# A change to a kernel

A Trainium2 kernel in raw Bass. Each change is traced through the code before it is run; then its result is given, and at the end why.

## The inputs

The reference program's inputs, by name, type and shape:

~~~text
x: float32 [8, 128, 512]
ctx_4096: float32 [8, 128, 512]
mask_BxSxS2_bk0: bool [8, 128, 128]
L0_attn_Wqkv: float32 [512, 384]
L0_attn_bqkv: float32 [384]
L0_attn_Wo: float32 [128, 512]
L0_attn_bo: float32 [512]
L0_xattn_position_bias: float32 [32, 128, 128]
L0_xattn_ln_weight: float32 [512]
L0_xattn_w_q: float32 [4096, 512]
L0_xattn_w_k: float32 [4096, 512]
L0_xattn_w_v: float32 [4096, 512]
L0_xattn_w_out: float32 [512, 4096]
L0_ffn_base_W: float32 [512, 512]
L0_ffn_router_W: float32 [8, 512]
L0_ffn_lora_A: float32 [8, 512, 16]
L0_ffn_lora_B: float32 [8, 16, 512]
~~~

## The kernel

This version passes the check below. Parts that the changes do not touch are left out, as marked.

~~~python
from contextlib import ExitStack
import concourse.bass as bass
from concourse import mybir
ALU = mybir.AluOpType
ACT = mybir.ActivationFunctionType
AX = mybir.AxisListType
F32 = mybir.dt.float32
F32R = mybir.dt.float32r
P = 128
B = 8
C = 512
KC = C // P
T = B * P
HEADS = 32
PAIR = 2
GROUPS = HEADS // PAIR
# ... lines 17 to 26 stand in the diff
SCORE_SCALE = float(P) ** -0.5
LORA_SCALE = 32 / 16
SLOTS = 7
A11_AT, S_C, S_D, A_LAST = slice(0, 1), slice(1, 3), slice(3, 5), slice(5, 7)
PIECE = PAIR * C
QKA, WV, WO, QKB = range(4)
Q_COLS, K_COLS = slice(0, C), slice(C, 2 * C)
# ... lines 34 to 40 left out
def decoder_kernel(nc, x, ctx_t, mask, w_qkv, b_qkv, w_o, b_o, ln_w, pos_bias, weights, w_base, w_routed, w_lora_b,
                   out):
    with ExitStack() as ctx:
        base = [-(-nc.sbuf_base // 64) * 64]
        def region(size):
            at = base[0]
            base[0] += -(-size // 32) * 32
            return at
        def put(name, at, shape, dt=F32):
            return nc.alloc_sbuf_tensor_at(name, shape, dt, offset=at)
# ... lines 51 to 55 left out
        def sem(name):
            return ctx.enter_context(nc.semaphore(name))
        KB = 1024
        acc = sb("acc", [P, B, C])
        ctx_at, x_at = region(56 * KB), region(56 * KB)
# ... lines 61 to 63 left out
        for name, at in (("ctx", ctx_at), ("x", x_at)):
# ... lines 65 to 75 left out
        rows = put("rows", rows_at, [P, B, C])
        xt = [put("xt_hi", x_at, [P, KC, T], F32R), put("xt_lo", x_at + 16 * KB, [P, KC, T], F32R)]
# ... lines 78 to 88 left out
        mask_raw = put("mask_raw", rows_at + 14 * KB, [P, B, P], mask.dtype)
        kt, qt = st
        v = put("v", turn_at, [P, PAIR, B, P])
        wo = [put("wo_hi", w_at + 14 * KB, [P, PAIR, C], F32R), put("wo_lo", w_at + 18 * KB, [P, PAIR, C], F32R)]
        wo_last = [put("wo_last_hi", w_at, [P, PAIR, C], F32R), put("wo_last_lo", w_at + 4 * KB, [P, PAIR, C], F32R)]
        raw_o = raw[1][:, :, :].rearrange("p a n -> p (a n)")
        probs = [put(f"probs{j + 1}", ctx_at + 4 * KB * j, [P, B, P]) for j in range(PAIR)]
        first_probs = [put(f"first_probs{j + 1}", w_at + 14 * KB + 4 * KB * j, [P, B, P]) for j in range(PAIR)]
        probs_t = [put("probs_t1", ctx_at + 8 * KB, [P, 4, B, QUAD]), put("probs_t2", w_at + 22 * KB, [P, 4, B, QUAD])]
        by_block = [t[:, :, :].rearrange("p b n -> p (b n)").rearrange("p (c b q) -> p c b q", c=4, b=B)
# ... lines 99 to 109 stand in the diff
        ident = sb("ident", [P, P])
        earlier = sb("earlier", [P, NE, NE])
        minus_half = sb("minus_half", [P, 2, HALF])
        stats = sb("stats", [P, B, 6])
        mean_var = sb("mean_var", [P, B, 2])
        spread = sb("spread", [P, 2, B])
        rstd = sb("rstd", [P, 2, B])
# ... lines 117 to 125 left out
        logits = sb("logits", [P, B, NE])
        gates = sb("gates", [P, B, NE])
        rank = sb("rank", [P, B, NE])
        top = sb("top", [P, B])
        top_sum = sb("top_sum", [P, B])
        assert base[0] <= nc.sbuf_usable_end
        beats, ties = (probs_t[0][:, n, :, :].rearrange("p b (e j) -> p (b e) j", j=NE) for n in (0, 1))
# ... lines 133 to 151 stand in the diff
        small_loaded = sem("small_loaded")
        b_o_loaded = sem("b_o_loaded")
        ctx_loaded = [sem(f"ctx_loaded{s}") for s in range(4)]
        raw_loaded = [sem(f"raw_loaded{p}") for p in range(2)]
        mask_loaded = sem("mask_loaded")
        bias_loaded = sem("bias_loaded")
        ffn_loaded = sem("ffn_loaded")
# ... lines 159 to 175 left out
        rows_ready = sem("rows_ready")
        rows_ready_v = sem("rows_ready_v")
        rows_t_done = sem("rows_t_done")
        xt_hi_ready = sem("xt_hi_ready")
        xt_lo_ready = sem("xt_lo_ready")
# ... lines 181 to 218 left out
        probs_t1_copied = sem("probs_t1_copied")
# ... lines 220 to 223 left out
        out_added = sem("out_added")
        ffn_hi_ready = sem("ffn_hi_ready")
        ffn_lo_ready = sem("ffn_lo_ready")
        routed_done = sem("routed_done")
# ... lines 228 to 238 stand in the diff
        def spans(layer, i):
            return 2 * layer + i + 2
        def cols(i, n=P):
            return slice(n * i, n * (i + 1))
# ... lines 243 to 246 left out
        def _(sp):
            for b in range(HALF):
                sp.dma_start(acc[:, b, :], x[:, b, :]).then_inc(x_loaded[b], 16)
            sp.dma_start(raw_a[:, QKV_COLS], w_qkv).then_inc(raw_qkv_loaded, 16)
            for b in range(HALF, B):
                sp.dma_start(acc[:, b, :], x[:, b, :]).then_inc(x_loaded[b], 16)
# ... lines 253 to 261 left out
            def fetch_out(g):
                for i in range(PAIR):
                    sp.dma_start(raw_o[:, cols(i, C)], weights[g, WO, :, cols(i, C)]).then_inc(raw_loaded[1], 16)
            def fetch_ctx(n, slot, k, j):
                sp.dma_start(tok_raw[OF_CTX][:, slot, :, :],
                             ctx_t[:, 2 * k:2 * k + 2, cols(j, BANK)]).then_inc(ctx_loaded[n], 16)
# ... lines 268 to 302 left out
            sp.wait_ge(rows_t_done, 4 * KC)
# ... lines 304 to 325 left out
            def load_keys(g, j):
                sp.wait_ge(scores_done, 2 * PAIR * (g - 1) + 2 * j + 4)
                sp.dma_start(kt[:, j, :, :].rearrange("p j n -> p (j n)"),
                             keys[g, :, cols(j, T)]).then_inc(k_loaded[j], 16)
# ... lines 330 to 362 left out
            store_blocks(0, 1)
            load_probs_t(0, 1)
            fetch_queries(2)
            next_out(1)
# ... lines 367 to 378 stand in the diff
                load_values(g)
                load_keys(g + 1, 1)
                store_blocks(g, 0)
                load_probs_t(g, 0)
# ... lines 383 to 398 left out
            for b in range(B):
                sp.wait_ge(result_ready, b + 1)
                sp.dma_start(out[:, b, :], acc[:, b, :]).then_inc(stored, 16)
            sp.wait_ge(stored, 16 * B)
        @block.gpsimd
        def _(pool):
# ... lines 405 to 413 left out
            pool.affine_select(out=earlier[:, :, :], in_=earlier[:, :, :], compare_op=ALU.is_gt, fill=0.0, base=0,
                               pattern=[[1, NE], [-1, NE]], channel_multiplier=0).then_inc(consts_ready, 1)
# ... lines 416 to 421 left out
            def root(layer, h, count):
                n = 2 if layer == 1 else 1
                pool.wait_ge(spread_ready, count)
# ... lines 425 to 434 left out
            def sum_weights(p, m, free=None):
# ... lines 436 to 440 left out
                pool.tensor_tensor(s[:, 1, :], a21, a22, ALU.add).then_inc(w_made[p], 1)
                pool.wait_ge(w_made[p], 4 * m + 1)
                pool.tensor_tensor(s[:, 2, :], s[:, 1, :], a11, ALU.subtract).then_inc(w_made[p], 1)
# ... lines 444 to 446 left out
                pool.tensor_tensor(s[:, 3, :], a12, s[:, 2, :], ALU.subtract).then_inc(w_made[p], 1)
                pool.tensor_tensor(s[:, 4, :], a11, a21, ALU.subtract).then_inc(w_made[p], 1)
# ... lines 449 to 453 left out
            def add_mask(g, j):
# ... lines 455 to 457 left out
                pool.tensor_tensor(bias_mask[j][:, :, :], mask_add[:, :, :],
                                   bias[:, j, :].unsqueeze(1).to_broadcast([P, B, P]),
                                   ALU.add).then_inc(bias_mask_ready, 1)
            def low_out(g, to=wo):
                pool.wait_ge(wo_hi_ready, g + 1)
                pool.tensor_tensor(to[1][:, :, :].rearrange("p j n -> p (j n)"), raw_o,
                                   to[0][:, :, :].rearrange("p j n -> p (j n)").bitcast(F32),
                                   ALU.subtract).then_inc(wo_lo_ready, 1)
# ... lines 466 to 468 left out
            pool.wait_ge(xt_hi_ready, KC + 1)
            sum_weights(0, 0)
            pool.wait_ge(w_o_hi_ready, 1)
            pool.tensor_tensor(wq[1][:, OUT_COLS], raw_a[:, OUT_COLS], wq[0][:, OUT_COLS].bitcast(F32),
                               ALU.subtract).then_inc(w_o_lo_ready, 1)
# ... lines 474 to 489 left out
            def normalise_probs(g, j, last=False, of=probs):
                for i in range(2):
# ... lines 492 to 495 left out
                    elif not isinstance(s, int) or s:
                        pool.wait_ge(blocks_turned, 2 * s - 1 + i)
                    pool.tensor_tensor(weighed[i][:, :, :], of[j][:, half(i), :],
                                       row_scale[:, j, half(i)].unsqueeze(2).to_broadcast([P, HALF, P]),
                                       ALU.mult).then_inc(probs_ready, 1)
            add_mask(1, 0)
            normalise_probs(0, 0, of=first_probs)
            sum_for_queries(1)
            normalise_probs(0, 1, of=first_probs)
            add_mask(1, 1)
# ... lines 506 to 512 stand in the diff
                if not last:
                    sum_for_queries(g + 1)
                if then is not None:
                    then()
                normalise_probs(g, 0, last)
                if last:
                    low_out(g, wo_last)
                normalise_probs(g, 1, last)
                if not last:
# ... lines 522 to 530 left out
            root(2, slice(2, HALF), 7)
            root(2, half(1), 8)
        @block.tensor
        def _(pe):
            def three_pass(out_ap, pairs, start=True, stop=True, again=False):
                n = len(pairs) * 3
                k = 0
                for lhs, rhs in pairs:
                    for a, b in ((0, 0), (0, 1), (1, 0)):
                        ins = pe.matmul(out_ap, lhs[a], rhs[b], start=start and k == 0, stop=stop and k == n - 1,
# ... lines 541 to 571 stand in the diff
                    ins.then_inc(rows_t_done, 1)
            def turn_first_rows():
                for k in range(2):
                    pe.wait_ge(rows_ready, k + 1)
                    for c in range(KC):
                        for b in (2 * k, 2 * k + 1):
                            ins = pe.transpose(ROWS_T[0][c][:, cols(b)], rows[:, b, cols(c)], ident[:, :])
                        if k == 1:
                            ins.then_inc(rows_t_done, 1)
            def follow_rows(out_ap, lhs, i):
                for c in range(KC):
                    pe.wait_ge(xt_lo_ready, KC * i + c + 1)
# ... lines 584 to 611 left out
            def weigh_values(s, values_of, turned_probs, halves=(0, 1)):
                for i in halves:
                    pe.wait_ge((probs_t0_copied, probs_t1_copied)[i], s + 1)
# ... lines 615 to 621 left out
            def own_out(i):
                pe.wait_ge(ot_lo_ready, i + 1)
                pe.wait_ge(w_o_lo_ready, 1)
                for b in range(HALF * i, HALF * (i + 1)):
                    if i:
                        pe.wait_ge(out_added, b - HALF + 1)
                    elif b == len(SC):
                        pe.wait_ge(values_copied, 2)
                    three_pass(OWN_OUT[b][:, :], [([s[:, cols(b)] for s in ot0], w_o_s)]).then_inc(out_done, 1)
            def project(n, p, m, of, slots=range(SLOTS), odd=False, same=False, follow=None):
                y, other = (QK[1], QK[0]) if odd else (QK[0], QK[1])
                for s in slots:
# ... lines 634 to 648 left out
                    three_pass(to[:, :],
                               [([h[:, s, cols(k)] for h in w[p]], [h[:, s, k, :] for h in tok[of]])
                                for k in range(2)], start=s in (0, 1, 5), again=True).then_inc(product_done, 1)
            def project_ctx(n, slots=range(SLOTS), **kw):
                project(n, n % 2, n // 2, OF_CTX, slots, odd=n % 2 == 1, **kw)
            def head_scores(g, j, banks=SC):
                s = PAIR * g + j + 1
                if j == 0 and (not isinstance(g, int) or g):
                    pe.wait_ge(out_added, B * g - 2)
# ... lines 658 to 662 left out
            def weigh_head_values(g, j, halves=(0, 1), last=False):
                s = PAIR * g + j + 1
                banks = VO if last and j else TO
                pe.wait_ge(v_loaded, 64 * g + 64)
                if not last:
                    pe.wait_ge(probs_t_loaded[j], 64 * g + 64)
                if banks is TO:
                    pe.wait_ge(ot_lo_ready, 2 * s)
                if j == 0:
                    pe.wait_ge(out_added, B * g + HALF)
                for i in halves:
                    if last:
                        pe.wait_ge((probs_t0_copied, probs_t1_copied)[i], 1 + j + 1)
                    if banks is VO:
                        pe.wait_ge(out_added, B * g + 6 + i + 1)
                    for t in range(HALF):
                        b = HALF * i + t
                        ins = pe.matmul(banks[i][:, cols(t)], v[:, j, b, :], probs_t[j][:, :, b, :], start=True, stop=True)
                    ins.then_inc(pv_done, 1)
            def turn_last_probs(j):
                for i in range(2):
                    pe.wait_ge(probs_ready, 2 * (HEADS - 1 + j) + i + 1)
                    if j:
                        pe.wait_ge((probs_t0_copied, probs_t1_copied)[i], 2)
# ... lines 687 to 689 left out
            def project_out(g, some=range(B)):
                pe.wait_ge(wo_lo_ready, g + 1)
                for b in some:
                    if b == 0:
                        pe.wait_ge(ot_lo_ready, 2 + 2 * PAIR * g + 3)
                        pe.wait_ge(out_added, B * (g + 1))
# ... lines 696 to 699 left out
                    elif b >= 6:
                        pe.wait_ge(out_added, B * (g + 1) + b - 5)
# ... lines 702 to 710 left out
            pe.wait_ge(xt_lo_ready, 2 * KC)
# ... lines 712 to 773 left out
            pair(GROUPS - 1, last=True)
            def last_out():
                g = GROUPS - 1
                def part(b, j):
                    return three_pass(LAST_OUT[b][:, :], [([s[:, j, cols(b)] for s in ot], [s[:, j, :] for s in wo_last])],
# ... lines 779 to 794 stand in the diff
                    part(b, 0)
# ... lines 796 to 847 stand in the diff
                for c in range(KC):
                    act.wait_ge(rows_t_done, 2 * KC * layer + KC * i + c + 1)
                    act.activation(xt[0][:, c, cols(i, BANK)], ROWS_T[layer][c][:, :], ACT.Copy,
                                   scale=1.0).then_inc(xt_hi_ready, 1)
            def take_rows(i):
                for c in range(KC):
                    act.wait_ge(rows_t_done, 2 * KC + KC * i + c + 1)
                    slot = ((0, 5), (6, 3))[i][c // 2]
                    act.activation(tok_raw[OF_X][:, slot, c % 2, :], ROWS_T[1][c][:, :], ACT.Copy,
                                   scale=ln_w_cols[:, c:c + 1]).then_inc(x_rows_copied, 1)
            def normalise(layer, i, some, last=True, ready=None):
                act.wait_ge(rstd_ready, ready or spans(layer, i))
                for b in some:
                    scale = rstd_rms[:, b:b + 1] if layer == 1 else rstd[:, 0, b:b + 1]
                    ins = act.activation(rows[:, b, :], acc[:, b, :], ACT.Identity, scale=scale, bias=shift[:, b:b + 1])
                if last:
                    ins.then_inc(rows_ready, 1)
# ... lines 865 to 871 left out
            def copy_probs_t(s, to):
                act.wait_ge(probs_turned, 2 * s + 1)
                act.copy(to[:, half(0), :], tiles(TO[0])).then_inc(probs_t0_copied, 1)
            def split_out(s, to, halves=(0, 1), banks=TO):
                for i in halves:
                    act.wait_ge(pv_done, 2 * s + i + 1)
                    act.copy(to(i), banks[i][:, :]).then_inc(ot_hi_ready, 1)
            def split_head_out(g, j, banks=TO):
                split_out(PAIR * g + j + 1, lambda i: ot[0][:, j, cols(i, BANK)], banks=banks)
# ... lines 881 to 888 left out
            def ctx_high(slot):
# ... lines 890 to 894 left out
                act.copy(tok[OF_CTX][0][:, slot, :, :], tok_raw[OF_CTX][:, slot, :, :]).then_inc(ctx_hi_ready, 1)
            def x_high(slot):
# ... lines 897 to 900 left out
                act.copy(tok[OF_X][0][:, slot, :, :], tok_raw[OF_X][:, slot, :, :]).then_inc(x_hi_ready, 1)
            def high(p, m, part, free=None):
# ... lines 903 to 908 left out
                at = (A11_AT, S_C, S_D, A_LAST)[part]
                of = (raw[p][:, 0:1, :], w_sum[p][:, S_C, :], w_sum[p][:, S_D, :], last_raw[p])[part]
                act.copy(w[p][0][:, at, :], of).then_inc(w_hi_ready[p], 1)
            def take(n, which, to, odd=False):
# ... lines 913 to 916 left out
                act.copy(to[:, i, j, :], (y, other, y, y)[which][:, :]).then_inc(act_took, 1)
            act.wait_ge(raw_qkv_loaded, 16)
            for part in range(3):
                act.copy(w_qkv_s[0][:, :, cols(part)], raw_qkv_s[:, :, cols(part)]).then_inc(w_qkv_hi_ready, 1)
# ... lines 921 to 925 left out
            act.copy(wq[0][:, OUT_COLS], raw_a[:, OUT_COLS]).then_inc(w_o_hi_ready, 1)
# ... lines 927 to 930 left out
            act.wait_ge(rows_t_done, 2 * KC)
# ... lines 932 to 1012 left out
            def high_out(g, to=wo):
                act.wait_ge(raw_loaded[1], 32 * (GROUPS + g + 1))
                act.copy(to[0][:, :, :].rearrange("p j n -> p (j n)"), raw_o).then_inc(wo_hi_ready, 1)
# ... lines 1016 to 1031 left out
            def pair(g, then=None, first=False, last=False):
# ... lines 1033 to 1049 left out
                for i in range(2):
                    exponentials(PAIR * g + 2, 1, probs[1], i)
                if not last:
                    high_for_queries(g + 1, (2, 3))
                if last:
                    act.wait_ge(product_done, SLOTS * (FIRST + GROUPS))
                    high_out(g, wo_last)
                    copy_last_probs(0)
                else:
                    act.wait_ge(out_done, B * (g + 1))
                    high_out(g)
# ... lines 1061 to 1068 stand in the diff
                act.copy(probs_t[j][:, :, half(0), :].rearrange("p a b q -> p b a q"),
                         QK[0][:, :].rearrange("p (b a q) -> p b a q", b=HALF, a=4)).then_inc(probs_t0_copied, 1)
            pair(1, first=True)
            for g in range(2, 2 + FFN_PARTS):
                pair(g, lambda: high_ffn(g - 2))
            with act.Fori(2 + FFN_PARTS, GROUPS - 1) as g:
                pair(g)
            pair(GROUPS - 1, last=True)
# ... lines 1077 to 1097 stand in the diff
                dve.wait_ge(out_done, B * n + b + 1)
                of = (banks or OUT)[b]
                dve.tensor_tensor(acc[:, b, :], of[:, :], acc[:, b, :], ALU.add).then_inc(out_added, 1)
            def row_stats(layer, b):
                if layer == 0:
                    dve.wait_ge(x_loaded[b], 16)
                else:
                    dve.wait_ge(out_added, (0, 0, B * GROUPS)[layer] + b + 1)
                dve.bn_stats(stats[:, b, :], acc[:, b, :]).then_inc(stats_step, 1)
# ... lines 1107 to 1111 left out
            def spreads(layer, h):
                var = mean_var[:, h, 1]
                dve.wait_ge(stats_step, B * layer + h.stop)
# ... lines 1115 to 1125 left out
            def normalise(h, count, signal=rows_ready):
                dve.wait_ge(rstd_ready, count)
                for b in range(h.start, h.stop):
                    ins = dve.tensor_scalar(rows[:, b, :], acc[:, b, :], mean_var[:, b, 0:1], rstd[:, 0, b:b + 1],
                                            ALU.subtract, ALU.mult)
                ins.then_inc(signal, 1)
            def add_normalised(i):
                h = half(i)
                dve.wait_ge(rstd_ready, spans(1, i))
                dve.tensor_scalar(gain[:, h], rstd[:, 0, h], 1.0, None, ALU.add)
                dve.tensor_tensor(offset[:, h], neg_mean[:, h], rstd[:, 0, h], ALU.mult).then_inc(norm_step, 1)
                dve.wait_ge(norm_step, i + 1)
                dve.wait_ge(rows_ready, spans(1, i))
# ... lines 1139 to 1142 left out
            def split_rows(layer, i, chunks=range(KC)):
                of_layer = {0: 0, 2: 1}[layer]
                for c in chunks:
                    dve.wait_ge(xt_hi_ready, 2 * KC * of_layer + KC * i + c + 1)
                    of, hi = ROWS_T[layer][c][:, :], xt[0][:, c, cols(i, BANK)].bitcast(F32)
                    dve.tensor_tensor(xt[1][:, c, cols(i, BANK)], of, hi, ALU.subtract).then_inc(xt_lo_ready, 1)
            def take_scores(g, j, i, banks=SC, to=probs):
# ... lines 1150 to 1155 left out
                dve.tensor_tensor(to[j][:, half(i), :], tiles(banks[i]), bias_mask[j][:, half(i), :],
                                  ALU.add).then_inc(scores_biased, 1)
# ... lines 1158 to 1161 left out
            def own_probs(i):
# ... lines 1163 to 1165 left out
                dve.tensor_tensor(probs0[:, half(i), :], probs0[:, half(i), :],
                                  inv[:, 0, half(i)].unsqueeze(2).to_broadcast([P, HALF, P]),
                                  ALU.mult).then_inc(probs_ready, 1)
            def row_scales(g, j, i):
# ... lines 1170 to 1173 left out
                dve.tensor_tensor(row_scale[:, j, half(i)], inv[:, j, half(i)], has_key[:, half(i)],
                                  ALU.mult).then_inc(scale_ready, 1)
            def copy_probs_t(s, to):
                dve.wait_ge(probs_turned, 2 * s + 2)
                dve.tensor_copy(to[:, half(1), :], tiles(TO[1])).then_inc(probs_t1_copied, 1)
# ... lines 1179 to 1183 left out
            def copy_last_probs(j):
                dve.wait_ge(probs_turned, 2 + 2 * j + 2)
                dve.tensor_copy(probs_t[j][:, :, half(1), :].rearrange("p a b q -> p b a q"),
                                QK[1][:, :].rearrange("p (b a q) -> p b a q", b=HALF, a=4)).then_inc(probs_t1_copied, 1)
            def split_out(s, hi, lo, halves=(0, 1), banks=TO):
                for i in halves:
                    dve.wait_ge(ot_hi_ready, 2 * s + i + 1)
                    dve.tensor_tensor(lo(i), banks[i][:, :], hi(i).bitcast(F32), ALU.subtract).then_inc(ot_lo_ready, 1)
            def split_own_out(i):
                split_out(0, lambda i: ot0[0][:, cols(i, BANK)], lambda i: ot0[1][:, cols(i, BANK)], (i,))
            def split_head_out(g, j, halves=(0, 1), banks=TO):
                split_out(PAIR * g + j + 1, lambda i: ot[0][:, j, cols(i, BANK)], lambda i: ot[1][:, j, cols(i, BANK)],
                          halves, banks)
            def low(p, m, part):
                at = (A11_AT, S_C, S_D, A_LAST)[part]
# ... lines 1199 to 1202 left out
                dve.tensor_tensor(w[p][1][:, at, :], of, w[p][0][:, at, :].bitcast(F32),
                                  ALU.subtract).then_inc(w_lo_ready[p], 1)
# ... lines 1205 to 1329 left out
            def x_sum(*which):
                t = tok_raw[OF_X]
                dve.wait_ge(x_rows_copied, 2 * KC)
                for i in which:
# ... lines 1334 to 1336 left out
                    dve.tensor_tensor(t[:, to, :, :], t[:, a, :, :], t[:, b, :, :], ALU.subtract).then_inc(x_made, 1)
            def x_lows(*some):
                for slot in some:
                    dve.wait_ge(x_hi_ready, HIGH_X.index(slot) + 1)
                    dve.tensor_tensor(tok[OF_X][1][:, slot, :, :], tok_raw[OF_X][:, slot, :, :],
                                      tok[OF_X][0][:, slot, :, :].bitcast(F32), ALU.subtract).then_inc(x_lo_ready, 1)
# ... lines 1343 to 1345 left out
            def masks(i):
                if i == 0:
                    dve.wait_ge(mask_loaded, 16)
                    dve.tensor_scalar(mask_add[:, :, :], mask_raw[:, :, :], -1.0, -MASKED, ALU.add,
                                      ALU.mult).then_inc(mask_ready, 1)
# ... lines 1351 to 1444 left out
                add_out(g, 7)
            pair(1, first=True)
            with dve.Fori(2, GROUPS - 1) as g:
                pair(g)
# ... lines 1449 to 1487 stand in the diff
                ins.then_inc(route_step, 1)
# ... lines 1489 to 1498 stand in the diff
                                  ALU.subtract).then_inc(logits_ready, 1)
                dve.wait_ge(gates_exp, i + 1)
                flat = gates[:, h, :].rearrange("p t e -> p (t e)")
                others = gates[:, h, :].unsqueeze(2).to_broadcast([P, HALF, NE, NE])
                own = flat.unsqueeze(2).to_broadcast([P, HALF * NE, NE]).rearrange("p (t e) j -> p t e j", e=NE)
                beats4 = beats[:, :, :].rearrange("p (t e) j -> p t e j", e=NE)
                ties4 = ties[:, :, :].rearrange("p (t e) j -> p t e j", e=NE)
                before = earlier[:, :, :].unsqueeze(1).to_broadcast([P, HALF, NE, NE])
                chained(dve.tensor_tensor(beats4, others, own, ALU.is_gt))
                chained(dve.tensor_tensor(ties4, others, own, ALU.is_equal))
                chained(dve.tensor_tensor(ties4, ties4, before, ALU.mult))
                chained(dve.tensor_tensor(beats[:, :, :], beats[:, :, :], ties[:, :, :], ALU.add))
                chained(dve.tensor_reduce(rank[:, h, :].rearrange("p t e -> p (t e)"), beats[:, :, :], AX.X, ALU.add))
                chained(dve.scalar_tensor_tensor(out=logits[:, h, :], in0=rank[:, h, :], scalar=1.5,
                                                 in1=gates[:, h, :], op0=ALU.is_lt, op1=ALU.mult))
                chained(dve.tensor_reduce(top_sum[:, h], logits[:, h, :], AX.X, ALU.add))
                chained(dve.reciprocal(top[:, h], top_sum[:, h]))
# ... lines 1516 to 1544 stand in the diff
    import numpy as np
    import concourse.bacc as bacc
    from concourse.bass_utils import run_bass_kernel_spmd
    def chunked(a):
# ... lines 1549 to 1558 left out
    routed = np.zeros((C, ROUTED), f)
# ... lines 1560 to 1586 left out
~~~

## The check

Each version is built for the chip and then run in the instruction-level simulator with its race detector on. The run must end, and the outputs must be finite and agree with the reference within bounds. A version can fail by a data race, a semaphore race, a deadlock, NaN or inf, wrong values, a read of memory that it has not written, or a refusal by the build. The simulator fills memory that was never written with NaN and refuses most reads of bytes that still belong to an earlier tile.

## Change 1, to the kernel above

~~~diff
--- before.py
+++ after.py
@@ -17,10 +17,13 @@
 HALF = B // 2
 BANK = 512
 QUAD = 32
-FFN_PARTS = 4
 NE, NR = 8, 16
 ROUTED = NE * NR + NE
-ROUTED_AT = 256
+WIDE = NE + C
+FFN_AT = (0, 2 * WIDE, 4 * WIDE, 4 * WIDE + KC * NE * NR + C)
+FFN_PARTS = 3
+NEAR = 256
+NEAR_BASE, FAR = slice(0, NEAR - NE), slice(NEAR - NE, C)
 QKV_COLS, OUT_COLS = slice(0, KC * 3 * P), slice(KC * 3 * P, KC * 3 * P + C)
 EPS = 1e-5
 MASKED = -1e30
@@ -99,11 +102,12 @@
                     for t in probs]
         weighed = [put("weighed0", w_at + 26 * KB, [P, HALF, P]), put("weighed1", rows_at + 14 * KB, [P, HALF, P])]
         ot = [put("ot_hi", ctx_at + 12 * KB, [P, PAIR, T], F32R), put("ot_lo", ctx_at + 20 * KB, [P, PAIR, T], F32R)]
-        ffn_cols = KC * C + KC * ROUTED + C
+        ffn_cols = FFN_AT[-1]
         ffn = [put("ffn_hi", ctx_at + 28 * KB, [P, ffn_cols], F32R),
                put("ffn_lo", ctx_at + 42 * KB, [P, ffn_cols], F32R)]
         ffn_raw = put("ffn_raw", ctx_at + 42 * KB, [P, ffn_cols])
-        mid = probs[0]
+        wide_gates = probs[0]
+        mid_raw = put("mid_raw", ctx_at + 20 * KB, [P, T])
         b_qkv_cols = sb("b_qkv_cols", [P, 3])
         ln_w_cols = sb("ln_w_cols", [P, KC])
         has_key = sb("has_key", [P, B])
@@ -133,19 +137,20 @@
         raw_qkv_s = raw_a[:, QKV_COLS].rearrange("p (c n) -> p c n", c=KC)
         w_qkv_s = [t[:, QKV_COLS].rearrange("p (c n) -> p c n", c=KC) for t in wq]
         w_o_s = [t[:, OUT_COLS] for t in wq]
-        base_s = [t[:, 0:KC * C].rearrange("p (c n) -> p c n", c=KC) for t in ffn]
-        routed_s = [t[:, KC * C:KC * (C + ROUTED)].rearrange("p (c n) -> p c n", c=KC) for t in ffn]
-        lora_b_s = [t[:, KC * (C + ROUTED):ffn_cols] for t in ffn]
+        base_s = [t[:, 0:KC * WIDE].rearrange("p (c n) -> p c n", c=KC) for t in ffn]
+        lora_a_s = [t[:, KC * WIDE:KC * (WIDE + NE * NR)].rearrange("p (c n) -> p c n", c=KC) for t in ffn]
+        lora_b_s = [t[:, ffn_cols - C:ffn_cols] for t in ffn]
         keys = nc.dram_tensor("keys", [GROUPS, P, PAIR * T], F32).ap()
         values = nc.dram_tensor("values", [GROUPS, QUAD, PAIR * B, 4, 4, QUAD], F32).ap()
         by_blocks = nc.dram_tensor("by_blocks", [PAIR, 4, QUAD, 4, B * QUAD], F32).ap()
         bank = [ctx.enter_context(nc.psum_tensor(f"bank{i}", [P, BANK], F32)) for i in range(8)]
         QK, SC, TO, VO = bank[0:2], bank[2:4], bank[4:6], bank[6:8]
-        ROWS_T = (SC + TO, SC + TO, QK + TO)
+        ROWS_T = (SC + TO, SC + TO)
+        LAST_ROWS_T = (QK, VO, SC, SC)
         OWN_OUT = (SC + VO) * 2
         OUT = VO + TO + SC + VO
         LAST_OUT = (SC + QK + TO) + SC
-        BASE = SC + QK
+        FAR_OUT = QK + VO
         x_loaded = [sem(f"x_loaded{b}") for b in range(B)]
         raw_qkv_loaded = sem("raw_qkv_loaded")
         raw_o_loaded = sem("raw_o_loaded")
@@ -228,11 +233,15 @@
         route_step = sem("route_step")
         logits_ready = sem("logits_ready")
         gates_exp = sem("gates_exp")
-        mid_ready = sem("mid_ready")
-        mid_turned = sem("mid_turned")
+        gates_wide = sem("gates_wide")
+        gates_turned = sem("gates_turned")
+        mid_done = sem("mid_done")
+        mid_copied = sem("mid_copied")
+        near_done = sem("near_done")
+        far_done = sem("far_done")
+        mid_made = sem("mid_made")
         mid_hi_ready = sem("mid_hi_ready")
         mid_lo_ready = sem("mid_lo_ready")
-        ffn_done = sem("ffn_done")
         result_ready = sem("result_ready")
         def half(i):
             return slice(HALF * i, HALF * (i + 1))
@@ -367,12 +376,17 @@
             fetch_bias(2)
             sp.wait_ge(k_stored, 16 * (GROUPS - 2))
             def fetch_ffn(i):
-                quarter, n = ffn_cols // FFN_PARTS, 0
-                for src, width in ((w_base, KC * C), (w_routed, KC * ROUTED), (w_lora_b, C)):
-                    lo, hi = max(n, quarter * i), min(n + width, quarter * (i + 1))
-                    if lo < hi:
-                        sp.dma_start(ffn_raw[:, lo:hi], src[:, lo - n:hi - n]).then_inc(ffn_loaded, 16)
-                    n += width
+                at = ffn_raw[:, FFN_AT[i]:FFN_AT[i + 1]]
+                routed = w_routed.rearrange("p (c n) -> p c n", c=KC)
+                if i < 2:
+                    wide = at.rearrange("p (c n) -> p c n", c=2)
+                    sp.dma_start(wide[:, :, NE:WIDE], w_base.rearrange("p (c n) -> p c n", c=KC)[:, 2 * i:2 * i + 2, :]
+                                 ).then_inc(ffn_loaded, 16)
+                    sp.dma_start(wide[:, :, 0:NE], routed[:, 2 * i:2 * i + 2, NE * NR:ROUTED]).then_inc(ffn_loaded, 16)
+                else:
+                    sp.dma_start(at[:, 0:KC * NE * NR].rearrange("p (c n) -> p c n", c=KC),
+                                 routed[:, :, 0:NE * NR]).then_inc(ffn_loaded, 16)
+                    sp.dma_start(at[:, KC * NE * NR:], w_lora_b).then_inc(ffn_loaded, 16)
             def refill(g, ffn_part=None, ahead=2):
                 load_keys(g + 1, 0)
                 sp.wait_ge(pv_done, 2 * PAIR * g + 2)
@@ -506,7 +520,7 @@
             low_out(0)
             def low_ffn(i):
                 pool.wait_ge(ffn_hi_ready, i + 1)
-                at = cols(i, ffn_cols // FFN_PARTS)
+                at = slice(FFN_AT[i], FFN_AT[i + 1])
                 pool.tensor_tensor(ffn[1][:, at], ffn_raw[:, at], ffn[0][:, at].bitcast(F32),
                                    ALU.subtract).then_inc(ffn_lo_ready, 1)
             def pair(g, then=None, last=False):
@@ -541,31 +555,18 @@
                                         skip_group_check=again)
                         k += 1
                 return ins
-            def turn_last_rows():
-                for k in range(2):
-                    pe.wait_ge(rows_ready, 6 + k)
-                    pe.wait_ge(rows_ready_v, 2 + k)
-                    for c in range(KC):
-                        if k == 0 and c in (0, 2):
-                            pe.wait_ge(out_added, B * GROUPS + 4 + c)
-                        for b in (2 * k, 2 * k + 1):
-                            ins = pe.transpose(ROWS_T[2][c][:, cols(b)], rows[:, b, cols(c)], ident[:, :])
-                        if k == 1:
-                            ins.then_inc(rows_t_done, 1)
             def turn_rows(layer, i):
                 if i == 0 and layer:
                     pe.wait_ge(out_added, B)
-                pe.wait_ge(rows_ready, spans(layer, i) + (layer == 2))
-                if layer == 2:
-                    pe.wait_ge(rows_ready_v, 4)
-                elif layer == 0:
+                pe.wait_ge(rows_ready, spans(layer, i))
+                if layer == 0:
                     pe.wait_ge(rows_ready_v, 1)
                 for c in range(KC):
                     if i:
                         if layer == 1:
                             pe.wait_ge(x_rows_copied, c + 1)
                         else:
-                            pe.wait_ge(xt_lo_ready, (0, 0, 2 * KC)[layer] + c + 1)
+                            pe.wait_ge(xt_lo_ready, c + 1)
                     for t in range(HALF):
                         ins = pe.transpose(ROWS_T[layer][c][:, cols(t)],
                                            rows[:, HALF * i + t, cols(c)], ident[:, :])
@@ -779,16 +780,19 @@
                                       start=(j == 0), stop=(j == 1))
                 turn_last_probs(1)
                 weigh_head_values(g, 0, last=True)
-                weigh_head_values(g, 1, last=True)
+                weigh_head_values(g, 1, (0,), last=True)
                 pe.wait_ge(wo_lo_ready, GROUPS)
                 pe.wait_ge(out_added, B * g + 6)
                 pe.wait_ge(scores_biased, 2 * HEADS + 2)
                 pe.wait_ge(ot_lo_ready, 2 * HEADS - 1)
                 for b in range(HALF):
+                    if b == 3:
+                        pe.wait_ge(probs_t1_copied, 1 + PAIR)
                     part(b, 0)
                 pe.wait_ge(ot_lo_ready, 2 * HEADS + 1)
                 for b in range(HALF):
                     part(b, 1).then_inc(out_done, 1)
+                weigh_head_values(g, 1, (1,), last=True)
                 for b in range(HALF, B):
                     if b >= 6:
                         pe.wait_ge(out_added, B * GROUPS + b - 6 + 1)
@@ -796,52 +800,93 @@
                 pe.wait_ge(ot_lo_ready, 2 * HEADS + 2)
                 for b in range(HALF, B):
                     part(b, 1).then_inc(out_done, 1)
-            last_out()
-            def routed(i):
-                for pair_of in range(2):
+                    if b == 5:
+                        turn_last_rows(0)
+            def turn_last_rows(p):
+                if p < 2:
+                    pe.wait_ge(rows_ready_v, 2 + p)
+                pe.wait_ge(rows_ready, (6, 7, 8, 8)[p])
+                if p == 0:
+                    pe.wait_ge(out_added, B * GROUPS + HALF)
+                elif p == 2:
+                    pe.wait_ge(mid_made, 1)
+                elif p == 3:
+                    pe.wait_ge(xt_lo_ready, 2 * KC + 2 * p)
+                for m in range(2):
+                    for c in (2 * m, 2 * m + 1):
+                        for b in (2 * p, 2 * p + 1):
+                            ins = pe.transpose(LAST_ROWS_T[p][m][:, cols(2 * (c % 2) + b % 2)], rows[:, b, cols(c)],
+                                               ident[:, :])
+                    ins.then_inc(rows_t_done, 1)
+            def near_bank(t, at=slice(0, NEAR)):
+                return TO[t // 2][:, NEAR * (t % 2) + at.start:NEAR * (t % 2) + at.stop]
+            def near(i, some):
+                for t in some:
+                    b = HALF * i + t
+                    if i:
+                        pe.wait_ge(result_ready, 2 * (t // 2) + 2)
+                    else:
+                        pe.wait_ge(out_added, B * GROUPS + HALF + t // 2 + 1)
                     for c in range(KC):
-                        if pair_of == 0:
-                            pe.wait_ge(xt_lo_ready, 2 * KC + KC * i + c + 1)
-                        for n in range(2):
-                            ins = three_pass(VO[n][:, slice(ROUTED_AT * pair_of, ROUTED_AT * pair_of + ROUTED)],
-                                             [([s[:, c, cols(HALF * i + 2 * pair_of + n)] for s in xt],
-                                               [s[:, c, :] for s in routed_s])], start=(c == 0), stop=(c == KC - 1))
+                        pe.wait_ge(xt_lo_ready, 2 * KC + 2 * (b // 2) + c // 2 + 1)
+                        ins = three_pass(near_bank(t), [([s[:, c, cols(b)] for s in xt],
+                                                         [s[:, c, 0:NEAR] for s in base_s])],
+                                         start=(c == 0 and t % 2 == 0), stop=(c == KC - 1), again=True)
+                if some[-1] == HALF - 1:
                     ins.then_inc(routed_done, 1)
-            def base_out(i, some):
+            def far(i, some):
                 for t in some:
                     b = HALF * i + t
                     if i:
                         pe.wait_ge(result_ready, t + 1)
-                    elif t >= len(SC):
-                        pe.wait_ge(xt_lo_ready, 2 * KC * 2)
-                    three_pass(BASE[t][:, :],
-                               [([s[:, c, cols(b)] for s in xt], [s[:, c, :] for s in base_s])
-                                for c in range(KC)], stop=False)
-            def turn_mids(i):
-                pe.wait_ge(mid_ready, i + 1)
+                    three_pass(FAR_OUT[t][:, 0:FAR.stop - FAR.start],
+                               [([s[:, c, cols(b)] for s in xt], [s[:, c, NEAR:WIDE] for s in base_s])
+                                for c in range(KC)])
+            def mids(i):
+                if i == 0:
+                    pe.wait_ge(out_added, B * GROUPS + 7)
+                three_pass(SC[0][:, :], [([s[:, c, :] for s in lora_a_s], [s[:, c, cols(i, BANK)] for s in xt])
+                                         for c in range(KC)]).then_inc(mid_done, 1)
+            def turn_gates(i):
+                if i == 0:
+                    pe.wait_ge(out_added, B * (GROUPS + 1))
+                pe.wait_ge(gates_wide, i + 1)
                 for t in range(HALF):
-                    ins = pe.transpose(TO[i][:, cols(t)], mid[:, HALF * i + t, :], ident[:, :])
-                ins.then_inc(mid_turned, 1)
-            def lora(i):
+                    ins = pe.transpose(SC[1][:, cols(t)], wide_gates[:, HALF * i + t, :], ident[:, :])
+                ins.then_inc(gates_turned, 1)
+            def lora(i, k):
                 pe.wait_ge(mid_lo_ready, i + 1)
-                for t in range(HALF):
+                for t in (2 * k, 2 * k + 1):
                     b = HALF * i + t
-                    three_pass(BASE[t][:, :], [([s[:, 0, cols(b)] for s in ot], lora_b_s)],
-                               start=False).then_inc(ffn_done, 1)
-            turn_last_rows()
+                    ins = three_pass(near_bank(t, slice(NE, NEAR)),
+                                     [([s[:, 0, cols(b)] for s in ot], [s[:, NEAR_BASE] for s in lora_b_s])],
+                                     start=False, again=True)
+                ins.then_inc(near_done, 1)
+                for t in (2 * k, 2 * k + 1):
+                    b = HALF * i + t
+                    three_pass(FAR_OUT[t][:, 0:FAR.stop - FAR.start],
+                               [([s[:, 0, cols(b)] for s in ot], [s[:, FAR] for s in lora_b_s])],
+                               start=False, again=True).then_inc(far_done, 1)
+            last_out()
             pe.wait_ge(ffn_lo_ready, FFN_PARTS)
-            routed(0)
-            pe.wait_ge(out_added, B * (GROUPS + 1))
-            base_out(0, (0,))
-            turn_rows(2, 1)
-            base_out(0, (1, 2, 3))
-            turn_mids(0)
-            routed(1)
-            lora(0)
-            base_out(1, (0, 1, 2))
-            turn_mids(1)
-            base_out(1, (3,))
-            lora(1)
+            near(0, (0,))
+            turn_last_rows(1)
+            near(0, (1, 2, 3))
+            mids(0)
+            far(0, (0, 1))
+            turn_gates(0)
+            far(0, (2, 3))
+            turn_last_rows(2)
+            lora(0, 0)
+            turn_last_rows(3)
+            lora(0, 1)
+            near(1, (0, 1, 2, 3))
+            mids(1)
+            far(1, (0, 1))
+            turn_gates(1)
+            far(1, (2, 3))
+            lora(1, 0)
+            lora(1, 1)
         @block.scalar
         def _(act):
             def split_rows(layer, i):
@@ -1061,8 +1106,8 @@
                 if then is not None:
                     then()
             def high_ffn(i):
-                act.wait_ge(ffn_loaded, 16 * (1, 2, 4, 6)[i])
-                at = cols(i, ffn_cols // FFN_PARTS)
+                act.wait_ge(ffn_loaded, 32 * (i + 1))
+                at = slice(FFN_AT[i], FFN_AT[i + 1])
                 act.copy(ffn[0][:, at], ffn_raw[:, at]).then_inc(ffn_hi_ready, 1)
             def copy_last_probs(j):
                 act.wait_ge(probs_turned, 2 + 2 * j + 1)
@@ -1077,21 +1122,34 @@
             copy_last_probs(1)
             split_head_out(GROUPS - 1, 0)
             split_head_out(GROUPS - 1, 1, VO)
-            normalise(2, 0, (0,), ready=6)
-            normalise(2, 0, (2,), ready=7)
-            def split_last_rows(i):
-                for c in range(KC):
-                    act.wait_ge(rows_t_done, 4 * KC + KC * i + c + 1)
-                    act.activation(xt[0][:, c, cols(i, BANK)], ROWS_T[2][c][:, :], ACT.Copy,
+            def split_last_rows(p):
+                for m in range(2):
+                    act.wait_ge(rows_t_done, 4 * KC + 2 * p + m + 1)
+                    act.activation(xt[0][:, 2 * m:2 * m + 2, cols(p, 2 * P)],
+                                   LAST_ROWS_T[p][m][:, :].rearrange("p (c n) -> p c n", c=2), ACT.Copy,
                                    scale=1.0).then_inc(xt_hi_ready, 1)
-            split_last_rows(0)
-            normalise(2, 1, (4, 5), ready=8)
-            split_last_rows(1)
-            for i in range(2):
+            def exp_gates(i):
                 act.wait_ge(logits_ready, i + 1)
                 act.activation(gates[:, half(i), :], logits[:, half(i), :], ACT.Exp).then_inc(gates_exp, 1)
-                act.wait_ge(mid_turned, i + 1)
-                act.copy(ot[0][:, 0, cols(i, BANK)], TO[i][:, :]).then_inc(mid_hi_ready, 1)
+            def copy_mid(i):
+                act.wait_ge(mid_done, i + 1)
+                act.copy(mid_raw[:, cols(i, BANK)], SC[0][:, :]).then_inc(mid_copied, 1)
+            def high_mid(i):
+                act.wait_ge(mid_made, i + 1)
+                act.copy(ot[0][:, 0, cols(i, BANK)], mid_raw[:, cols(i, BANK)]).then_inc(mid_hi_ready, 1)
+            normalise(2, 0, (0,), ready=6)
+            split_last_rows(0)
+            normalise(2, 0, (2,), ready=7)
+            split_last_rows(1)
+            exp_gates(0)
+            normalise(2, 1, (4, 5, 6, 7), ready=8)
+            copy_mid(0)
+            high_mid(0)
+            split_last_rows(2)
+            split_last_rows(3)
+            exp_gates(1)
+            copy_mid(1)
+            high_mid(1)
         @block.vector
         def _(dve):
             def add_out(n, b, banks=None):
@@ -1449,39 +1507,41 @@
             pair(GROUPS - 1, last=True)
             copy_last_probs(1)
             split_head_out(GROUPS - 1, 0)
-            split_head_out(GROUPS - 1, 1, banks=VO)
-            def normalise_last(some, count):
+            split_head_out(GROUPS - 1, 1, (0,), VO)
+            def normalise_last(b, count):
                 dve.wait_ge(rstd_ready, count)
-                for b in some:
-                    ins = dve.tensor_scalar(rows[:, b, :], acc[:, b, :], mean_var[:, b, 0:1], rstd[:, 0, b:b + 1],
-                                            ALU.subtract, ALU.mult)
-                ins.then_inc(rows_ready_v, 1)
+                dve.tensor_scalar(rows[:, b, :], acc[:, b, :], mean_var[:, b, 0:1], rstd[:, 0, b:b + 1],
+                                  ALU.subtract, ALU.mult).then_inc(rows_ready_v, 1)
             def add_last(b):
                 add_out(GROUPS, b, LAST_OUT)
+            def split_last_rows(p):
+                for m in range(2):
+                    dve.wait_ge(xt_hi_ready, 2 * KC + 2 * p + m + 1)
+                    at = (slice(None), slice(2 * m, 2 * m + 2), cols(p, 2 * P))
+                    dve.tensor_tensor(xt[1][at], LAST_ROWS_T[p][m][:, :].rearrange("p (c n) -> p c n", c=2),
+                                      xt[0][at].bitcast(F32), ALU.subtract).then_inc(xt_lo_ready, 1)
             add_last(0)
             row_stats(2, 0)
             add_last(1)
             row_stats(2, 1)
             add_last(2)
             spreads(2, slice(0, 2))
+            split_head_out(GROUPS - 1, 1, (1,), VO)
             row_stats(2, 2)
+            normalise_last(1, 6)
             add_last(3)
-            normalise_last((1,), 6)
             row_stats(2, 3)
             spreads(2, slice(2, HALF))
             add_last(4)
-            normalise_last((3,), 7)
+            split_last_rows(0)
+            normalise_last(3, 7)
             add_last(5)
-            split_rows(2, 0, (0,))
             add_last(6)
-            split_rows(2, 0, (1,))
             add_last(7)
-            split_rows(2, 0, (2, 3))
+            split_last_rows(1)
             for b in range(HALF, B):
                 row_stats(2, b)
             spreads(2, half(1))
-            normalise_last((6, 7), 8)
-            split_rows(2, 1)
             steps = [0]
             def chained(ins):
                 steps[0] += 1
@@ -1489,10 +1549,10 @@
                 dve.wait_ge(route_step, steps[0])
             def route(i):
                 h = half(i)
-                dve.wait_ge(routed_done, 2 * (i + 1))
+                dve.wait_ge(routed_done, i + 1)
                 for n in range(2):
-                    tile_pair = VO[n][:, :].rearrange("p (t n) -> p t n", t=2)[:, :, NE * NR:NE * NR + NE]
-                    ins = dve.tensor_copy(rank[:, h, :].rearrange("p (t n) e -> p n t e", n=2)[:, n], tile_pair)
+                    tile_pair = TO[n][:, :].rearrange("p (t n) -> p t n", t=2)[:, :, 0:NE]
+                    ins = dve.tensor_copy(rank[:, HALF * i + 2 * n:HALF * i + 2 * n + 2, :], tile_pair)
                     chained(ins)
                 chained(dve.tensor_reduce(top[:, h], rank[:, h, :], AX.X, ALU.max))
                 dve.tensor_tensor(logits[:, h, :], rank[:, h, :], top[:, h].unsqueeze(2).to_broadcast([P, HALF, NE]),
@@ -1516,29 +1576,38 @@
                 chained(dve.scalar_tensor_tensor(out=rank[:, h, :], in0=logits[:, h, :], scalar=LORA_SCALE,
                                                  in1=top[:, h].unsqueeze(2).to_broadcast([P, HALF, NE]),
                                                  op0=ALU.mult, op1=ALU.mult))
-                for t in range(HALF):
-                    b = HALF * i + t
-                    at = ROUTED_AT * (t // 2)
-                    mids = VO[t % 2][:, at:at + NE * NR].rearrange("p (e r) -> p e r", e=NE)
-                    ins = dve.tensor_tensor(mid[:, b, :].rearrange("p (e r) -> p e r", e=NE), mids,
-                                            rank[:, b, :].unsqueeze(2).to_broadcast([P, NE, NR]), ALU.mult)
-                ins.then_inc(mid_ready, 1)
-            def split_mid(i):
+                dve.tensor_copy(wide_gates[:, h, :].rearrange("p t (e r) -> p (t e) r", e=NE),
+                                rank[:, h, :].rearrange("p t e -> p (t e)").unsqueeze(2).to_broadcast(
+                                    [P, HALF * NE, NR])).then_inc(gates_wide, 1)
+            def weigh_mid(i):
+                at = cols(i, BANK)
+                dve.wait_ge(mid_copied, i + 1)
+                dve.wait_ge(gates_turned, i + 1)
+                dve.tensor_tensor(mid_raw[:, at], mid_raw[:, at], SC[1][:, :], ALU.mult).then_inc(mid_made, 1)
                 dve.wait_ge(mid_hi_ready, i + 1)
-                dve.tensor_tensor(ot[1][:, 0, cols(i, BANK)], TO[i][:, :], ot[0][:, 0, cols(i, BANK)].bitcast(F32),
+                dve.tensor_tensor(ot[1][:, 0, at], mid_raw[:, at], ot[0][:, 0, at].bitcast(F32),
                                   ALU.subtract).then_inc(mid_lo_ready, 1)
-            def results(i):
-                for t in range(HALF):
-                    b = HALF * i + t
-                    dve.wait_ge(ffn_done, b + 1)
-                    dve.tensor_tensor(acc[:, b, :], BASE[t][:, :], acc[:, b, :], ALU.add).then_inc(result_ready, 1)
+            def results(i, k):
+                dve.wait_ge(near_done, 2 * i + k + 1)
+                for n in range(2):
+                    b, at = HALF * i + 2 * k + n, NEAR * n
+                    dve.tensor_tensor(acc[:, b, NEAR_BASE], TO[k][:, at + NE:at + NEAR], acc[:, b, NEAR_BASE], ALU.add)
+                for n in range(2):
+                    b = HALF * i + 2 * k + n
+                    dve.wait_ge(far_done, b + 1)
+                    dve.tensor_tensor(acc[:, b, FAR], FAR_OUT[2 * k + n][:, 0:FAR.stop - FAR.start], acc[:, b, FAR],
+                                      ALU.add).then_inc(result_ready, 1)
             dve.wait_ge(consts_ready, 1)
             route(0)
-            split_mid(0)
-            results(0)
+            weigh_mid(0)
+            split_last_rows(2)
+            results(0, 0)
+            split_last_rows(3)
+            results(0, 1)
             route(1)
-            split_mid(1)
-            results(1)
+            weigh_mid(1)
+            results(1, 0)
+            results(1, 1)
 def kernel(x, ctx_4096, mask_BxSxS2_bk0, L0_attn_Wqkv, L0_attn_bqkv, L0_attn_Wo, L0_attn_bo,
            L0_xattn_position_bias, L0_xattn_ln_weight, L0_xattn_w_q, L0_xattn_w_k, L0_xattn_w_v, L0_xattn_w_out,
            L0_ffn_base_W, L0_ffn_router_W, L0_ffn_lora_A, L0_ffn_lora_B):
~~~

### Trace

1. Hunks in order.
 - Constants: `WIDE` = 520, `FFN_AT` = (0, 1040, 2080, 3104), `FFN_PARTS` 4→3, column splits `NEAR`, `NEAR_BASE`, `FAR`.
 - SBUF: `ffn_cols` = 3104; `wide_gates` on `probs[0]`; `mid_raw` at `ctx_at + 20 * KB`.
 - Views `base_s`, `lora_a_s`, `lora_b_s`; bank lists `LAST_ROWS_T`, `FAR_OUT`.
 - Seven semaphores added, three removed.
 - SP: `fetch_ffn`. Pool: `low_ffn` slice.
 - PE: second half of the last `weigh_head_values` moved; last-row transposes go by pairs of blocks; `near`, `far`, `mids`, `turn_gates`, `lora`.
 - ACT and DVE: matching tails.

2. Sizes and columns. The old count was 2048 + 544 + 512 = 3104, so the 12416 bytes per partition are unchanged. A `WIDE` chunk holds 8 router columns and 512 base columns. Parts 0 and 1 hold two chunks each, and part 2 holds 4·128 lora-A columns and 512 lora-B. `near` takes 0:256 (router and base 0:248) and `far` takes 256:520, which is 264 columns. Every output column is covered once, and every matmul is within 512 columns of one bank.

3. FFN load counts. Each part issues two DMAs, and `act.wait_ge(ffn_loaded, 32 * (i + 1))` asks 32, 64, 96. Can part 1's increments meet part 0's wait? The Trainium skill's DMA page says two in-flight DMAs sharing a semaphore can fill each other's count. The loops that place the fetches are in left-out lines; the old waits 16, 32, 64, 96 shared the semaphore over the same per-pair steps. `ffn_raw` and `ffn_lo` share bytes, and `low_ffn` subtracts in place after `ffn_hi_ready`. Nothing printed makes a failure here.

4. `mid_raw` covers ctx 20–24 KB, exactly `ot_lo[:, 0, :]`. Does `copy_mid(0)` destroy operands of `last_out`? It waits `mid_done` 1, from a matmul queued behind all of `last_out`, and MATMULs complete in order. In `weigh_mid` the last subtraction reads `mid_raw[:, at]` and writes `ot[1][:, 0, at]` at the same addresses, element for element, after ACT's `mid_hi_ready`. Half 1 uses columns 512:1024, apart from what `lora(0, k)` reads.

5. The split of `weigh_head_values`. It used to wait for `probs_t1_copied` 3 before QK[1] was overwritten. Now `if b == 3: pe.wait_ge(probs_t1_copied, 1 + PAIR)` does so before `LAST_OUT[3]` = QK[1]; half 0 waits `probs_t0_copied` 3 before QK[0]. `pv_done` goes 65, then 66. ACT gives `ot_hi` 65, DVE `ot_lo` 65, and PE runs `part(0..3, 1)` and then half 1. DVE gets through `add_last(0)` to `add_last(2)` on those parts and then waits for `ot_hi` 66, which ACT supplies after PE's `pv_done` 66, and PE raises that without waiting for more of DVE. No cycle.

6. Early row writes. `rows[1]` is written by DVE after its half-1 split, and `rows[0]` by ACT after `pv_done` 66, so neither runs ahead of the late `v` and `probs_t` reads. ACT can write `xt` columns 0:256 while `part(6, 1)` still reads `wo_last`. The line placing `w_at` is left out, so an overlap with `x_at` to `x_at + 32 * KB` cannot be shown.

7. `turn_last_rows(0)` uses QK after `out_added` 132, so blocks 2 and 3 have been read. `rows_ready_v` is 1 from layer 0, then 2 and 3; `rows_ready` is 6, 7, 8. It sits between `part(5, 1)` and `part(6, 1)`, whose open groups are in SC, so they keep their bits. `turn_last_rows(1)` uses VO; `ot_lo_ready` 66, waited earlier in `last_out`, closes the VO reads. ACT waits `rows_t_done` 17..24 and DVE `xt_hi_ready` 9..16, as produced.

8. `near(0)`: t = 0, 1 wait `out_added` 133 (TO[0] was block 4), t = 2, 3 wait 134 (TO[1] was block 5). `start=(c == 0 and t % 2 == 0)` clears the whole bank once; the odd tile's first matmul finds clear bits in its columns and overwrites, the idiom on the skill's PSUM page. The transposes between go to VO. `far(0)` reuses QK after `xt_lo_ready` 10 and VO after 12, so both splits have read them.

9. SC in the tail. `mids(0)` waits `out_added` 135, `turn_gates(0)` 136. `turn_last_rows(2)` overwrites SC[0:2] after `mid_made` 1: that product waited `mid_copied` and itself read SC[1], which closes both. `turn_last_rows(3)` waits `xt_lo_ready` 14, after pair 2's splits. `mids(1)` follows `near(1)`, whose tiles 6 and 7 wait up to 16, so pair 3 is also read. `turn_gates(1)` is behind the same wait.

10. Cross-engine cycle in the middle?
 - DVE: `route(0)`, `weigh_mid(0)`, split 2, results(0,0), split 3, results(0,1), `route(1)`.
 - PE: turn 2, `lora(0, 0)`, turn 3, `lora(0, 1)`, `near(1)`.
 - ACT: exp, normalise 4–7, copy, high, splits 2 and 3, exp.
 Turn 2 needs `mid_made` and `rows_ready` 8, both available; `lora(0, 0)` needs `mid_lo_ready` 1, which DVE raises before split 2; turn 3 needs split 2, which precedes `results(0, 0)`. `near(1)` needs `result_ready` 2 and 4, from `lora(0, *)` already issued. It runs through.

11. Reads against writes in results. `near_done` k + 1 means both tiles of TO[k] are accumulated; `lora(0, 1)` then touches TO[1] and VO while DVE reads TO[0] and QK. `far_done` b + 1 guards each far bank. For half 1, `far` waits `result_ready` t + 1, and `near_done` 3, 4 and `far_done` 5..8 match. The near add has no increment of its own, but `result_ready` comes from a later DVE add; ScalarE and VectorE are strict FIFO, so the store of `acc[:, b, :]` and `near(1)` follow it.

12. `route` reads TO after `routed_done` 1 or 2, when all four tiles are done; PE writes only other banks until `mid_lo_ready`. Tile t = 2n, 2n + 1 of TO[n] goes to `rank` rows 4i + 2n, 4i + 2n + 1, so order holds. The gate transpose gives [expert·rank, token], matching lora-A as stationary with `xt` moving. The DVE product has one PSUM input. `beats` and `ties` sit on `probs_t[0]`, last read in `last_out`.

13. No fault follows from the printed lines. The riskiest access is the reuse of SC by gates, mids and rows, closed by `pe.wait_ge(mid_made, 1)` and the `xt_lo_ready` waits. The remaining doubt is the unprinted placement of `w_at` and the fetch loop. The forecast is a pass.

Verdict before the run: it passes the check (chance of passing: 85 in 100).

### Result

The version passed the check. It also gave the right result on a Trainium2 chip.

## Why change 1 passed

A near version failed with a data race:

~~~text
PsumBankConflict: PSUM bank conflict (core 0): DVE READ(bank4) and the earlier PE WRITE(bank4) both use PSUM bank 4, partitions 0-31, and nothing orders them: the earlier instruction is PE instruction #3649 and engine DVE is only synchronized with PE instructions through #3646.
Prior Instruction I-3617 :  PE Matmult out=[dt.float32@bank4_set+264:[[512, 128], [1, 248]]] in=[dt.float32r@ffn_hi_101_set+2592:[[3104, 128], [1, 248]], dt.float32r@ot_lo_100_set+128:[[2048, 128], [1, 128]]] start_tensor_calc=False stop_tensor_calc=True tile_size=(128, 128) tile_position=(0, 0) 
[cut]
~~~

From that version to this one (the hunks that bear on the fault; 4 others are left out):

~~~diff
--- before.py
+++ after.py
@@ -831,5 +832,5 @@
                         ins = three_pass(near_bank(t), [([s[:, c, cols(b)] for s in xt],
                                                          [s[:, c, 0:NEAR] for s in base_s])],
-                                         start=(c == 0), stop=(c == KC - 1))
+                                         start=(c == 0 and t % 2 == 0), stop=(c == KC - 1), again=True)
                 if some[-1] == HALF - 1:
                     ins.then_inc(routed_done, 1)
@@ -854,14 +855,17 @@
                     ins = pe.transpose(SC[1][:, cols(t)], wide_gates[:, HALF * i + t, :], ident[:, :])
                 ins.then_inc(gates_turned, 1)
-            def lora(i, some):
+            def lora(i, k):
                 pe.wait_ge(mid_lo_ready, i + 1)
-                for t in some:
+                for t in (2 * k, 2 * k + 1):
                     b = HALF * i + t
-                    three_pass(near_bank(t, slice(NE, NEAR)),
-                               [([s[:, 0, cols(b)] for s in ot], [s[:, NEAR_BASE] for s in lora_b_s])],
-                               start=False, again=True)
+                    ins = three_pass(near_bank(t, slice(NE, NEAR)),
+                                     [([s[:, 0, cols(b)] for s in ot], [s[:, NEAR_BASE] for s in lora_b_s])],
+                                     start=False, again=True)
+                ins.then_inc(near_done, 1)
+                for t in (2 * k, 2 * k + 1):
+                    b = HALF * i + t
                     three_pass(FAR_OUT[t][:, 0:FAR.stop - FAR.start],
                                [([s[:, 0, cols(b)] for s in ot], [s[:, FAR] for s in lora_b_s])],
-                               start=False, again=True).then_inc(ffn_done, 1)
+                               start=False, again=True).then_inc(far_done, 1)
             last_out()
             pe.wait_ge(ffn_lo_ready, FFN_PARTS)
@@ -1583,12 +1588,13 @@
                 dve.tensor_tensor(ot[1][:, 0, at], mid_raw[:, at], ot[0][:, 0, at].bitcast(F32),
                                   ALU.subtract).then_inc(mid_lo_ready, 1)
-            def results(i, some):
-                for t in some:
-                    b = HALF * i + t
-                    dve.wait_ge(ffn_done, b + 1)
-                    at = NEAR * (t % 2)
-                    dve.tensor_tensor(acc[:, b, NEAR_BASE], TO[t // 2][:, at + NE:at + NEAR], acc[:, b, NEAR_BASE],
-                                      ALU.add)
-                    dve.tensor_tensor(acc[:, b, FAR], FAR_OUT[t][:, 0:FAR.stop - FAR.start], acc[:, b, FAR],
+            def results(i, k):
+                dve.wait_ge(near_done, 2 * i + k + 1)
+                for n in range(2):
+                    b, at = HALF * i + 2 * k + n, NEAR * n
+                    dve.tensor_tensor(acc[:, b, NEAR_BASE], TO[k][:, at + NE:at + NEAR], acc[:, b, NEAR_BASE], ALU.add)
+                for n in range(2):
+                    b = HALF * i + 2 * k + n
+                    dve.wait_ge(far_done, b + 1)
+                    dve.tensor_tensor(acc[:, b, FAR], FAR_OUT[2 * k + n][:, 0:FAR.stop - FAR.start], acc[:, b, FAR],
                                       ALU.add).then_inc(result_ready, 1)
             dve.wait_ge(consts_ready, 1)
~~~

Two 256-column tiles share each TO bank, through `TO[t // 2][:, NEAR * (t % 2) + ...]`. The change could break most easily where DVE drains one tile while PE still accumulates into its neighbour.

`lora(i, k)` issues both near accumulations, then `ins.then_inc(near_done, 1)`, and only then the far ones. `dve.wait_ge(near_done, 2 * i + k + 1)` precedes both near adds in `results`, so PE is finished with TO[k].

The near version's `results` waited for `ffn_done` b + 1, one tile at a time. The message's write starts at bank4 + 264 = 256 + 8 and reads `ot_lo` + 128, so it is tile 1 of half 0. It is the third of three passes, #3649; DVE was synchronized through #3646, which fits the end of tile 0's far group. The DVE reader is likely tile 0's near add, since only the DVE access's bank is printed.

Deciding rule: two engines may not use one bank and quadrant unordered, even at disjoint columns. The message enforces it, and the skill's PSUM page says the hardware raises an error.

The near version's `start=(c == 0)` also let an odd tile clear its neighbour's bits, so the later accumulation would overwrite the even tile's base sums (not run by itself). `start=(c == 0 and t % 2 == 0)` prevents that.

The trace in hindsight. The forecast was right. Step 11 decided it: `near_done` k + 1 means both tiles of TO[k] are accumulated, and for half 1 the values are 3 and 4, as recounted. Step 8 closed the other shared-bank risk, the single `start` per bank.

Step 13 put the greatest risk at SC; the near run shows it at TO.

Steps 3 and 6 leaned on left-out lines, the fetch loop and the place of `w_at`. The pass shows no conflict there in the simulator; the chip's right result is one sample and does not prove the shared `ffn_loaded` count safe on every schedule. Step 11's strict-FIFO argument for the near add without its own increment rests on queue order; the skill page speaks of the queue, not of completion.

To carry over. When two accumulation tiles are packed into one PSUM bank and quadrant, check that the reader's semaphore covers the last matmul into either tile that PE issues without waiting for the read, and, where the first tile is added to again after the second has begun, that only the first matmul there carries `start` (or none does, after a memset to 0).
